# A change to a kernel

A Trainium2 kernel in raw Bass. Each change is traced through the code before it is run; then its result is given, and at the end why.

## The inputs

The reference program's inputs, by name, type and shape:

~~~text
x: float32 [64, 256, 256]
ctx_768: float32 [64, 77, 192]
L0_xattn_Wq: float32 [256, 512]
L0_xattn_Wk: float32 [192, 512]
L0_xattn_Wv: float32 [192, 512]
L0_xattn_Wo: float32 [512, 256]
L0_xattn_bo: float32 [256]
L0_ffn_sim_matrix: float32 [256, 16]
L0_ffn_gates: float32 [16]
L0_ffn_q_proj: float32 [16, 256, 64]
L0_ffn_k_proj: float32 [16, 256, 64]
L0_ffn_v_proj: float32 [16, 256, 64]
L0_ffn_o_proj: float32 [16, 64, 256]
~~~

## The kernel

This version passes the check below. Parts that the changes do not touch are left out, as marked.

~~~python
import concourse.bass as bass
from concourse import mybir
from concourse.alu_op_type import AluOpType as ALU
from contextlib import ExitStack
F32 = mybir.dt.float32
F32R = mybir.dt.float32r
U32 = mybir.dt.uint32
ACT = mybir.ActivationFunctionType
AX = mybir.AxisListType
def xattn_moe_kernel(nc, x, ctx_in, Wq, Wk, Wv, Wo, bo, sim_matrix, gates, q_proj, k_proj, v_proj, o_proj, out, rw_dram):
    B, T, C = x.shape
    NC, DC = ctx_in.shape[1:]
    P = 128
    NT = T // P
    CC = C // P
    INNER = Wq.shape[1]
    D = 64
    H = INNER // D
    HC = INNER // P
    GB = 3
# ... lines 21 to 25 left out
    PC = (HN + P - 1) // P
    REST = HN - (PC - 1) * P
    E = sim_matrix.shape[1]
    QKV = 3 * D
    EP = E // 2
    assert DC == P + D
    EPS = 1e-5
    TINY = 1e-12
    SCALE = D ** -0.5
    MASKED = -1e30
    BIG = 3e38
    A_ORDER = ("E0", "S0", "S1", "S2", "S3", "E1", "E2", "PT0", "PT1", "PT2", "E3", "M1", "XT", "M2", "M3", "Y", "L1", "L2")
# ... lines 38 to 44 left out
    SLOT = {job: slot for jobs in JOBS for slot, job in jobs.items()}
    OPENING = (("ct", 0), ("k", 0), ("k", 1), ("g", 0), ("g", 1), ("xT", 0), ("k", 2), ("g", 2), ("g", 3), ("k", 3), ("g", 4),
# ... lines 47 to 51 left out
    B_FILLS, B_BANKS = B_QKV + NT * EP, 3
    C_QK, C_S, C_PT, C_PV = 0, 1, 2, 3
    assert B_FILLS % B_BANKS == 0
    HB = H // 2
# ... lines 56 to 64 left out
    def at(per_batch, n, which):
        return per_batch * n + which + 1
    def on(n):
        return 0 <= n < B
    def job(i, slot):
        if slot not in JOBS[i % 3] or i < -1:
            return None
        kind, f = JOBS[i % 3][slot]
# ... lines 73 to 83 left out
        for at_step in range(-1, i + 1):
# ... lines 85 to 105 left out
    FIRST_Dblock = 6
# ... lines 107 to 110 left out
    with es:
        def sb(name, shape, dt=F32):
            return es.enter_context(nc.sbuf_tensor(name, shape, dt))
        def split(name, shape):
            return sb(name + "_hi", shape, F32R), sb(name + "_lo", shape, F32R)
        def sem(name):
            return es.enter_context(nc.semaphore(name))
        wq = sb("wq", [P, H, C], F32R)
# ... lines 119 to 122 left out
        wo2 = split("wo2", [P, EP, C])
        wsim = [t[:, :, 0:E] for t in wqkv]
        bo_all = sb("bo_all", [P, C])
        sig = sb("sig", [P, E])
        ident = sb("ident", [P, P])
        causal = sb("causal", [P, T])
        expo = sb("expo", [P, 2 * NT])
        iota = sb("iota", [P, E])
# ... lines 131 to 148 stand in the diff
        both = sb("both", [P, 2, 2, KP], F32R)
        only = sb("only", [P, 2, 2, KP], F32R)
        draft = sb("draft", [P, 2, 4 * C], F32R)
        gq = sb("gq", [P, HC, CC, 2, 2 * NC], F32R)
        uo = sb("uo", [P, PC, 2, C], F32R)
        s_max = sb("s_max", [P, 2 * NT, HB])
        pT_hi = sb("pT_hi", [P, PC * T], F32R)
        pT_lo = sb("pT_lo", [P, PC * T], F32R)
        pT = [w_[:, :].rearrange("p (a b) -> p a b", a=PC) for w_ in (pT_hi, pT_lo)]
        p_sum = sb("p_sum", [P, 2, 2, NT, HB])
# ... lines 159 to 183 left out
        x2n = mix[:, 2:2 + NT, :]
# ... lines 185 to 194 left out
        banks_b = [es.enter_context(nc.psum_tensor(f"bank_b{k}", [P, 512], F32)) for k in range(B_BANKS)]
        banks_c = [es.enter_context(nc.psum_tensor(f"bank_c{k}", [P, 512], F32)) for k in range(2)]
        def bank_a(slot):
            return banks_a[A_ORDER.index(slot) % A_BANKS]
        def first_bank(kind, f):
            return banks_a[OPENING.index((kind, f)) % A_BANKS]
        def bank_job(gm, kind, f):
# ... lines 202 to 209 stand in the diff
            return bank_a(f"PT{k}") if n else first_bank("pT", k)
        def bank_b(fill):
            return banks_b[fill % B_BANKS]
        def bank_y(n):
            return bank_a("Y") if n else banks_c[0]
        def bank_c(fill):
            return banks_c[{C_QK: 1, C_S: 0, C_PT: 1, C_PV: 0}[fill]]
        bank_rT = banks_c[0]
        def bank_y2(n, t):
            if n == B - 1:
                return (banks_c[1], banks_a[1])[t][:, 0:C]
            return (banks_a[0] if n == B - 2 else banks_c[1])[:, t * C:(t + 1) * C]
# ... lines 222 to 227 stand in the diff
        ct_fill, ct_hi, ct_evac = sem("ct_fill"), sem("ct_hi"), sem("ct_evac")
        kv_fill, kv_hi, kv_evac = sem("kv_fill"), sem("kv_hi"), sem("kv_evac")
        g_fill, g_hi, g_evac = sem("g_fill"), sem("g_hi"), sem("g_evac")
        u_fill, u_hi, u_evac = sem("u_fill"), sem("u_hi"), sem("u_evac")
        g_in, u_in = sem("g_in"), sem("u_in")
        draft_out = [sem(f"draft_out{k}") for k in range(FIRST_Dblock)]
        first_out = [sem(f"first_out{k}") for k in range(FIRST_Dblock)]
        wq_fill, wq_hi = sem("wq_fill"), sem("wq_hi")
        b_fill, b_hi, b_evac = sem("b_fill"), sem("b_hi"), sem("b_evac")
        rT_fill, y2_fill, y2_evac = sem("rT_fill"), sem("y2_fill"), sem("y2_evac")
        c_fill, c_hi, c_evac = sem("c_fill"), sem("c_hi"), sem("c_evac")
        x_in, ct_in, y_out = sem("x_in"), sem("ct_in"), sem("y_out")
# ... lines 240 to 246 stand in the diff
        top_ready, idx_ready = sem("top_ready"), sem("idx_ready")
        pool_step = sem("pool_step")
        g_ready, e_ready, w_ready, w_sum_ready = sem("g_ready"), sem("e_ready"), sem("w_ready"), sem("w_sum_ready")
        rw_ready, qkv_ready, v2_ready = sem("rw_ready"), sem("qkv_ready"), sem("v2_ready")
        rwT_ready, rwT_out, rw_all_in, aT2_ready = sem("rwT_ready"), sem("rwT_out"), sem("rw_all_in"), sem("aT2_ready")
# ... lines 252 to 269 stand in the diff
            eng.sem_inc(passed, 1)
        SP_COLS = EP * T // 2
# ... lines 272 to 274 left out
        E4 = E // 4
# ... lines 276 to 283 left out
        def output_piece(k):
            heads = slice(k * HB, (k + 1) * HB)
            hi = wo[:, heads, :].rearrange("p a b -> p (a b)")
# ... lines 287 to 291 left out
        def chunked_piece(dst, src, n):
            cols = n * src.shape[2]
            hi, lo = [t.rearrange("p a b -> p (a b)") for t in dst]
            return ([(lambda s: s[:, 0:cols].rearrange("p (a b) -> p a b", a=n), src)], [(hi, lambda s: s[:, 0:cols])],
                    [(lo, hi, lambda s: s[:, 0:cols])])
        def context_piece(dst, src):
            hi, lo = dst
# ... lines 299 to 303 left out
        wq_rows = rw_all[:, 0:EP // 2, :].rearrange("p a b -> p (a b)").rearrange("p (a i) -> p a i", a=CC)
# ... lines 305 to 316 left out
        STAGE = (0, 1, 2, 0, 1, 2, 0, 1, 2, 3, 4, 1, 3, 4, 1, 3)
# ... lines 318 to 322 left out
        @block.sync
        def _(sp):
# ... lines 325 to 332 stand in the diff
                rows = ctx_in[GB * gm:min(GB * gm + GB, B), :, :].rearrange("b k d -> (b k) d")
                for k in range(2):
                    keys = slice(k * TK, min((k + 1) * TK, rows.shape[0]))
                    count = keys.stop - keys.start
                    if count > 0:
                        sp.dma_start(ct[0:count, k, 0:DC], rows[keys, :]).then_inc(ct_in, 16)
                        sp.dma_start(ct[0:count, k, DC:2 * P], rows[keys, P:DC]).then_inc(ct_in, 16)
            def store_g(gm, f):
                sp.wait_ge(g_evac, at(H, gm, f))
# ... lines 342 to 346 left out
            def store_u(gm, f):
                hc, slot, at_k = f // 2, (H + f) % FIRST_Dblock, draft_of(gm, "u", f)
# ... lines 349 to 386 left out
            def store(n):
                if n < B - 1:
                    sp.wait_ge(y2_evac, at(1, n, 0))
                    sp.dma_start(out[n, :, :].rearrange("(t p) c -> p t c", p=P), y_tile(n)[:, :, :]).then_inc(y_out, 16)
                    return
                for t in range(NT):
                    sp.wait_ge(y2_evac, at(1, n, t))
                    sp.dma_start(out[n, t * P:(t + 1) * P, :], y[:, t, :]).then_inc(y_out, 16)
            load_ctx(0)
            def load_weights(pieces):
                for k in pieces:
                    held = [p for p in range(k) if STAGE[p] == STAGE[k]]
                    if held:
                        sp.wait_ge(wt_ready, held[-1] + 1)
                    elif STAGE[k] >= 3:
                        sp.wait_ge(wq_twice, 2 * CC)
                    for view, src in PIECES[k][0]:
# ... lines 404 to 416 stand in the diff
                    if kind == "g":
                        store_g(gm, f)
                    elif kind == "u":
                        store_u(gm, f)
            def step(i):
                if i % 3 == 2 and i // 3 + 3 < GROUPS:
                    load_ctx(i // 3 + 3)
                if i % 3 == 2 and on(i + 1):
                    load_u(i + 1)
                if on(i + 2):
                    load_g(i + 2)
                turn(i, "E1")
# ... lines 429 to 434 stand in the diff
                    load_u(i + 2)
                if on(i + 3):
# ... lines 437 to 461 left out
            turn(-1, "M1")
            turn(-1, "L1")
# ... lines 464 to 469 stand in the diff
            turn(0, "M1")
            load_weights((15,))
# ... lines 472 to 477 left out
            sp.wait_ge(y_out, 16 * (B - 1 + NT))
        @block.tensor
        def _(pe):
# ... lines 481 to 486 left out
            def freed(slot, i):
                for back in range(A_BANKS, 3 * len(A_ORDER), A_BANKS):
                    place = A_ORDER.index(slot) - back
                    held, at_step = A_ORDER[place % len(A_ORDER)], i + place // len(A_ORDER)
                    if held[:2] == "PT":
                        if on(at_step + 1) and at_step >= 0:
                            return pe.wait_ge(pt_evac, at(3, at_step + 1, int(held[2])))
# ... lines 494 to 512 stand in the diff
                else:
                    taken(f if kind == "ct" else 0, kind, f)
# ... lines 515 to 531 left out
                    else:
                        pe.wait_ge(b_evac, b_read(n - 1, fill - B_BANKS + B_FILLS))
# ... lines 534 to 546 stand in the diff
                pe.wait_ge(ct_in, 64 * full + 32 * (gm + 1 - full))
                for tile, count in tiles:
                    for k in range(2):
                        last = nc.tensor.transpose(bank_job(gm, "ct", 0)[:, k * KP + tile * TK:k * KP + tile * TK + count],
                                                   ct[0:count, tile, k * P:(k + 1) * P], ident[0:count, 0:count])
# ... lines 552 to 567 left out
            def j_g(gm, f):
                hc, cc = f // 2, f % 2
# ... lines 570 to 587 left out
            def a_s(n, j):
                half, t = j // 2, j % 2
# ... lines 590 to 600 left out
            def a_pT(n, k):
                if k == 0:
                    pe.wait_ge(p_ready, at(2, n, 1))
                for t, chunk in ([(0, c) for c in range(PC - 1)], [(t, PC - 1) for t in range(NT)], [(1, c) for c in range(PC - 1)])[k]:
                    rows, col = (REST, t) if chunk == PC - 1 else (P, chunk)
# ... lines 606 to 608 left out
            def a_y(n, t):
# ... lines 610 to 618 left out
                for chunk in range(PC):
                    rows = slice(0, REST if chunk == PC - 1 else P)
# ... lines 621 to 625 left out
            def query_weights():
                pe.wait_ge(wq_twice, 2 * CC)
                for k in range(HB):
                    for e in range(2):
                        for cc in range(CC):
                            last = nc.tensor.transpose((banks_b[1:3] + banks_c)[k][:, e * C + cc * P:e * C + (cc + 1) * P],
                                                       stage[1 + cc][:, (2 * k + e) * P:(2 * k + e + 1) * P], ident[:, :])
# ... lines 633 to 639 stand in the diff
                last.then_inc(b_fill, 1)
            def b_qkv(n, j):
                fill, ep, t = B_QKV + j, j // NT, j % NT
                ring_b(n, fill)
                weights(n, W_QKV + ep)
                if ep == 0:
                    if n == 0:
                        pe.wait_ge(sim_step, 5)
                    pe.wait_ge(b_evac, b_read(n, B_XT + t))
                lo = 0 if ep == 0 else E + 2 * ep * QKV
                cols = slice(lo, E + 2 * (ep + 1) * QKV)
                for cc in range(CC):
                    last = product(bank_b(fill)[:, 0:cols.stop - lo], part(x2T, slice(None), cc, slice(t * P, (t + 1) * P)),
                                   part(wqkv, slice(None), cc, cols), cc == 0, cc == CC - 1)
                last.then_inc(b_fill, 1)
# ... lines 655 to 690 left out
            def c_y(n, quarter):
                t, half = quarter // 2, quarter % 2
# ... lines 693 to 714 left out
            for k, (kind, f) in enumerate(OPENING):
# ... lines 716 to 724 left out
                    j_v(0, f)
                elif kind == "g":
# ... lines 727 to 739 stand in the diff
                    gm, kind, f = job(i, slot)
                    freed(slot, i)
# ... lines 742 to 751 left out
            def step(i):
                nxt, ahead, now, before, earlier = i + 2, i + 1, i, i - 1, i - 2
                def do(n, fn, *k):
                    if on(n):
                        fn(n, *k)
                def fill(slot, n, fn, *k):
                    if on(n):
                        freed(slot, i)
                        fn(n, *k)
# ... lines 761 to 788 left out
                turn(i, "E3")
                do(before, b_qkv, 15)
# ... lines 791 to 797 stand in the diff
                    c_y(B - 2, 0)
                    c_y(B - 2, 1)
# ... lines 800 to 834 left out
            for k in range(3):
                freed(f"PT{k}", 0)
                a_pT(1, k)
# ... lines 838 to 845 stand in the diff
            freed("Y", 0)
            a_y(1, 0)
# ... lines 848 to 853 left out
        def _(act):
            copy = ACT.Copy
            def split_weights(k):
                act.wait_ge(wt_in[STAGE[k]], 16 * loads_before(k))
                for hi, view in PIECES[k][1]:
                    last = nc.scalar.activation(hi, view(stage[STAGE[k]]), copy)
                last.then_inc(wt_hi, 1)
# ... lines 861 to 871 stand in the diff
                    act.wait_ge(pad_done, 2)
                src = bank_job(gm, "ct", 0)[:, 0:2 * KP].rearrange("p (a b) -> p a b", a=2)
                act.wait_ge(ct_fill, at(1, gm, 0))
                nc.scalar.activation(cT[0][:, 0, keys], src[:, 0, keys], copy)
                nc.scalar.activation(cT[0][0:D, 1, keys], src[0:D, 1, keys], copy)
                nc.scalar.activation(cT[1][D:P, 1, keys], src[D:P, 1, keys], copy).then_inc(ct_hi, 1)
            def stacks(src, k, cols):
# ... lines 879 to 881 left out
                nc.scalar.activation(both[0:D, k, 1, cols], src[D:P, cols], copy).then_inc(kv_hi, 1)
# ... lines 883 to 898 left out
            def draft_free(gm, kind, f):
                i, slot = step_of(gm, kind, f), SLOT[kind, f]
# ... lines 901 to 920 left out
            def first_g(f):
                slot = f % FIRST_Dblock
# ... lines 923 to 927 left out
                nc.scalar.activation(dst[:, 0, :, 1:GB], src[:, :, NC:KEYS].rearrange("p h (b k) -> p h b k", b=GB - 1), copy).then_inc(g_hi, 1)
            def j_u(gm, f):
# ... lines 930 to 932 left out
                else:
                    slot = (H + f) % FIRST_Dblock
                    act.wait_ge(first_out[slot], first_stored(H + f)[slot])
                    if f >= FIRST_Dblock and f % 2 == 0:
                        act.wait_ge(uo_rows[(f - FIRST_Dblock) // 2], 16 * len(first_rows(f - FIRST_Dblock)))
                    dst = first_dblock[slot][0:TK, :]
                dst = dst.rearrange("p (h l c) -> p l h c", h=2, l=2)
                nc.scalar.activation(dst[:, 0], bank_job(gm, "u", f)[0:TK, :].rearrange("p (h c) -> p h c", h=2), copy).then_inc(u_hi, 1)
            def a_exp(n, j):
                half, t = j // 2, j % 2
                act.wait_ge(s_max_ready, at(2 * NT, n, j))
# ... lines 944 to 950 stand in the diff
                if k == 1:
                    nc.scalar.activation(pT[0][0:REST, PC - 1, :], bank_pt(n, 1)[0:REST, 0:T], copy).then_inc(pt_hi, 1)
                else:
                    t = k // 2
                    nc.scalar.activation(pT[0][:, 0:PC - 1, t * P:(t + 1) * P],
                                         bank_pt(n, k)[:, :].rearrange("p (a b) -> p a b", a=PC - 1), copy).then_inc(pt_hi, 1)
            def b_xT(n, t):
                act.wait_ge(b_fill, b_at(n, B_XT + t))
                nc.scalar.activation(x2T[0][:, :, t * P:(t + 1) * P], bank_b(B_XT + t)[:, 0:CC * P].rearrange("p (a b) -> p a b", a=CC),
                                     copy).then_inc(b_hi, 1)
# ... lines 961 to 963 left out
            def b_first(n, t):
# ... lines 965 to 969 left out
                    act.wait_ge(qkv_ready, at(NT, n - 1, t))
                for e in range(2):
# ... lines 972 to 987 stand in the diff
                else:
# ... lines 989 to 995 stand in the diff
            def c_qk(n):
                src = bank_c(C_QK)[:, 0:T]
# ... lines 998 to 1000 left out
                nc.scalar.activation(q_rows[0:D, :], src[0:D, :], copy)
                nc.scalar.activation(k_hi[n][D:P, :], src[D:P, :], copy)
                nc.scalar.activation(q_stack[n][D:P, :], src[0:D, :], copy)
                nc.scalar.activation(k_stack[n][0:D, :], src[D:P, :], copy).then_inc(c_hi, 1)
            def c_exp(n):
                for t in range(NT):
                    keys = slice(t * P, t * P + (t + 1) * P)
                    act.wait_ge(c_evac, c_read(n, C_S) - NT + 1 + t)
                    nc.scalar.activation(p2[:, keys], p2[:, keys], ACT.Exp, bias=m2[:, t:t + 1], scale=-1.0,
                                         accum_out=p2_sum[:, 0, t:t + 1]).then_inc(p2_exp, 1)
# ... lines 1011 to 1022 left out
            def c_rw(n):
# ... lines 1024 to 1028 left out
                for k in range(2):
                    nc.scalar.dma_start(rw_all[k * D:(k + 1) * D, :, :],
                                        rw_dram[:, :].rearrange("(a k) t -> k a t", k=2)[k].partition_broadcast(D)).then_inc(rw_all_in, 16)
            def c_pv(n):
                act.wait_ge(c_fill, c_at(n, C_PV))
                nc.scalar.activation(aT2[:, :], bank_c(C_PV)[:, 0:T], copy).then_inc(aT2_ready, 1)
            def c_mix(n, j):
# ... lines 1036 to 1038 left out
                nc.scalar.activation(mixs[0][:, 2 * j:2 * j + 2, :], mix[:, 2 * j:2 * j + 2, :], copy).then_inc(mix_hi, 1)
            for kind, f in OPENING:
                if kind == "ct":
                    j_ct(f)
                    if f == 0:
                        split_weights(W_K)
                elif kind == "k":
# ... lines 1046 to 1052 stand in the diff
                    j_g(0, f)
                elif kind == "u":
                    j_u(0, f)
                elif kind == "xT":
                    a_xT(f)
                elif kind == "s":
# ... lines 1059 to 1066 stand in the diff
                    act.wait_ge(small_in, 48)
                    nc.scalar.activation(half_e[:, :], sig[:, :], ACT.Exp, scale=-1.0).then_inc(sig_step, 1)
            def turn(i, slot):
                if job(i, slot):
                    gm, kind, f = job(i, slot)
# ... lines 1072 to 1081 left out
            def step(i):
                nxt, ahead, now, before, earlier = i + 2, i + 1, i, i - 1, i - 2
                def do(n, fn, *k):
                    if on(n):
                        fn(n, *k)
# ... lines 1087 to 1093 left out
                turn(i, "E1")
                turn(i, "E2")
                do(ahead, a_pT, 0)
# ... lines 1097 to 1112 stand in the diff
                do(now, b_first, 1)
                turn(i, "L1")
                do(before, c_pv)
# ... lines 1116 to 1136 left out
            split_weights(9)
            turn(0, "E1")
            split_weights(10)
# ... lines 1140 to 1146 stand in the diff
            split_weights(12)
            a_xT(2)
# ... lines 1149 to 1157 left out
        def _(dve):
# ... lines 1159 to 1166 left out
            V.memset(q_rows.bitcast(F32)[D:P, :], 0.0).then_inc(pad_done, 1)
            def split_weights(k):
                dve.wait_ge(wt_hi, k + 1 if k < CC else k + 1 - CC)
                for lo, hi, view in PIECES[k][2]:
                    last = V.tensor_tensor(lo, view(stage[STAGE[k]]), hi.bitcast(F32), ALU.subtract)
# ... lines 1172 to 1182 stand in the diff
                    V.bn_stats(stats[k][:, t, :], src[:, t, :]).then_inc(ln_stats[k], 1)
                for t in range(NT):
                    dve.wait_ge(ln_stats[k], at(2 * NT, n, t))
                    apart(dve)
# ... lines 1187 to 1197 stand in the diff
                dve.wait_ge(x_in, 16 * (n + 1))
                ln_a(0, n, xt)
            def ln2_a(n):
                dve.wait_ge(y_evac, at(1, n, 0))
                ln_a(1, n, x2_tiles[n % 3])
            def b_norm(n, k):
                if k == 0:
                    dve.wait_ge(ln_pow[1], at(1, n, 0))
                    V.tensor_tensor(rn[:, 0, :], pow_out[1][:, 0, :], pow_out[1][:, 1, :], ALU.mult).then_inc(rn_step, 1)
# ... lines 1207 to 1209 left out
                else:
                    dve.wait_ge(rn_step, at(3, n, 1))
# ... lines 1212 to 1221 stand in the diff
                dve.wait_ge(ct_hi, at(1, gm, 0))
                for rows, k in ((slice(0, P), 0), (slice(0, D), 1)):
                    last = V.tensor_tensor(cT[1][rows, k, keys], src[rows, k, keys], cT[0].bitcast(F32)[rows, k, keys],
                                           ALU.subtract)
                last.then_inc(ct_evac, 1)
            def stacks(src, k, cols):
                for e, rows in enumerate((slice(0, D), slice(D, P))):
# ... lines 1229 to 1236 left out
            def first_g(f):
                src = bank_job(0, "g", f)[:, 0:2 * KP].rearrange("p (h x) -> p h x", h=2)
                hi, lo = [gq[:, f // 2, f % 2, k, :].rearrange("p (h k) -> p h k", h=2) for k in range(2)]
                V.tensor_tensor(lo, src[:, :, 0:NC], hi.bitcast(F32), ALU.subtract)
                dst = first_dblock[f % FIRST_Dblock][:, 0:GB * 4 * NC].rearrange("p (b l h k) -> p l h b k", b=GB, l=2, h=2)
                V.tensor_tensor(dst[:, 1, :, 1:GB], src[:, :, NC:KEYS].rearrange("p h (b k) -> p h b k", b=GB - 1),
                                dst[:, 0, :, 1:GB].bitcast(F32), ALU.subtract).then_inc(g_evac, 1)
            def j_g(gm, f):
# ... lines 1245 to 1250 left out
                V.tensor_tensor(dst[:, 1], src.rearrange("p h (b k) -> p h b k", b=GB), dst[:, 0].bitcast(F32),
                                ALU.subtract).then_inc(g_evac, 1)
            def j_u(gm, f):
                dve.wait_ge(u_hi, at(H, gm, f))
                dst = (dblock[draft_of(gm, "u", f)] if gm else first_dblock[(H + f) % FIRST_Dblock])[0:TK, :].rearrange("p (h l c) -> p l h c", h=2, l=2)
                V.tensor_tensor(dst[:, 1], bank_job(gm, "u", f)[0:TK, :].rearrange("p (h c) -> p h c", h=2), dst[:, 0].bitcast(F32),
                                ALU.subtract).then_inc(u_evac, 1)
# ... lines 1258 to 1264 stand in the diff
                    dve.wait_ge(p_ready, at(2, n - 1, half))
                V.reciprocal(p_sum[:, half, 1, :, :], p_sum[:, half, 0, :, :]).then_inc(p_sum_ready, 1)
            def a_pT(n, k):
                dve.wait_ge(pt_hi, at(3, n, k))
                if k == 1:
                    V.tensor_tensor(pT[1][0:REST, PC - 1, :], bank_pt(n, 1)[0:REST, 0:T], pT[0][0:REST, PC - 1, :].bitcast(F32),
                                    ALU.subtract).then_inc(pt_evac, 1)
                else:
                    cols = slice(k // 2 * P, (k // 2 + 1) * P)
                    V.tensor_tensor(pT[1][:, 0:PC - 1, cols], bank_pt(n, k)[:, :].rearrange("p (a b) -> p a b", a=PC - 1),
                                    pT[0][:, 0:PC - 1, cols].bitcast(F32), ALU.subtract).then_inc(pt_evac, 1)
            def a_y(n):
                dve.wait_ge(y_fill, at(1, n, 0))
                dve.wait_ge(xb_ready, at(1, n, 0))
                V.tensor_tensor(x2_tiles[n % 3][:, :, :].rearrange("p a b -> p (a b)"), bank_y(n)[:, :],
                                xb[:, :, :].rearrange("p a b -> p (a b)"), ALU.add).then_inc(y_evac, 1)
# ... lines 1281 to 1307 left out
            def b_qkv(n, j):
                fill, ep, t = B_QKV + j, j // NT, j % NT
                dve.wait_ge(b_fill, b_at(n, fill))
                for k in range(2):
                    e = 2 * ep + k
                    src = bank_b(fill)[:, k * QKV:(k + 1) * QKV]
                    if ep == 1:
                        dve.wait_ge(acc_opened, at(NT, n, t))
                    else:
                        dve.wait_ge(b_evac, b_read(n, fill - NT) - 1 + k)
                    V.scalar_tensor_tensor(acc[:, t, k, :], src, rw[:, t, e:e + 1], acc[:, t, k, :],
                                           ALU.mult, ALU.add).then_inc(b_evac, 1)
# ... lines 1320 to 1327 left out
            def c_s(n):
                dve.wait_ge(c_fill, c_at(n, C_S))
                apart(dve)
                for t in range(NT):
                    keys = slice(t * P, t * P + (t + 1) * P)
                    V.tensor_tensor_reduce(out=p2[:, keys], in0=bank_c(C_S)[:, keys], in1=causal[:, T - (t + 1) * P:T],
                                           scale=-SCALE, scalar=BIG, op0=ALU.add, op1=ALU.min,
                                           accum_out=m2[:, t:t + 1]).then_inc(c_evac, 1)
# ... lines 1336 to 1377 left out
            def step(i):
                nxt, ahead, now, before, earlier = i + 2, i + 1, i, i - 1, i - 2
                def do(n, fn, *k):
                    if on(n):
                        fn(n, *k)
# ... lines 1383 to 1410 left out
                do(before, b_qkv, 15)
                turn(i, "E3")
# ... lines 1413 to 1431 stand in the diff
                do(now, b_qkv, 3)
                do(before, c_mix, 0)
# ... lines 1434 to 1444 left out
            def sim_squares():
                dve.wait_ge(small_in, 48)
                V.tensor_tensor(sim_sq[:, :, :], sim_raw[:, :, :], sim_raw[:, :, :], ALU.mult).then_inc(sim_step, 1)
# ... lines 1448 to 1466 left out
            for kind, f in OPENING:
# ... lines 1468 to 1480 left out
                    if f == 7:
                        sim_squares()
# ... lines 1483 to 1488 stand in the diff
                    if f == 2:
                        sim_sums()
# ... lines 1491 to 1531 left out
            b_qkv(0, 3)
            split_weights(11)
# ... lines 1534 to 1541 stand in the diff
            a_y(1)
            turn(0, "L1")
# ... lines 1544 to 1549 left out
        def _(pool):
            G = nc.gpsimd
            CHAIN = 9
            G.memset(ident[:, :], 0.0).then_inc(pool_step, 1)
            G.memset(causal[:, :], 0.0).then_inc(pool_step, 1)
            G.iota(iota_i[:, :], pattern=[[1, E]], base=0, channel_multiplier=0).then_inc(pool_step, 1)
# ... lines 1556 to 1558 left out
            G.affine_select(out=causal[:, :], in_=causal[:, :], compare_op=ALU.is_ge, fill=MASKED, base=P,
                            pattern=[[-1, T]], channel_multiplier=1).then_inc(pool_step, 1)
            G.tensor_copy(iota[:, :], iota_i[:, :]).then_inc(pool_step, 1)
# ... lines 1562 to 1564 left out
            pool.wait_ge(wq_in, 16)
            for cc in range(CC):
                for r in range(2):
                    G.tensor_copy(stage[1 + cc][:, 0:SP_COLS].rearrange("p (h k d) -> p h k d", h=H, k=2)[:, :, r, :],
                                  wq_rows[:, cc, :].rearrange("p (h d) -> p h d", h=H)).then_inc(wq_twice, 1)
# ... lines 1570 to 1586 stand in the diff
                    pool.wait_ge(small_in, 48)
                else:
                    pool.wait_ge(y_evac, at(1, n - 1, 0))
                G.tensor_tensor(xb[:, :, :], xt[:, :, :], bo_all[:, :].unsqueeze(1).to_broadcast([P, NT, C]),
                                ALU.add).then_inc(xb_ready, 1)
            def b_route_1(n):
                pool.wait_ge(top_ready, at(4, n, 3))
                apart(pool)
                G.tensor_scalar(z_top[:, :], top[:, :, 0], 0.0, None, ALU.max).then_inc(pool_step, 1)
                G.tensor_scalar(g[:, :, :], z[:, :, :], 0.0, None, ALU.max).then_inc(pool_step, 1)
                G.tensor_scalar(busy[:, :], top[:, :, 0], 0.0, 2.0 * E, ALU.is_gt, ALU.mult).then_inc(pool_step, 1)
                G.tensor_scalar(act_on[:, :, :], z[:, :, :], 0.0, None, ALU.is_gt).then_inc(pool_step, 1)
                pool.wait_ge(pool_step, chain(n, 1))
                G.tensor_tensor(g[:, :, :], g[:, :, :], z_top[:, :].unsqueeze(2).to_broadcast([P, NT, E]),
                                ALU.subtract).then_inc(g_ready, 1)
# ... lines 1602 to 1655 left out
            def step(i):
                nxt, ahead, now, before, earlier = i + 2, i + 1, i, i - 1, i - 2
                def do(n, fn, *k):
                    if on(n):
                        fn(n, *k)
# ... lines 1661 to 1713 left out
~~~

## The check

Each version is built for the chip and then run in the instruction-level simulator with its race detector on. The run must end, and the outputs must be finite and agree with the reference within bounds. A version can fail by a data race, a semaphore race, a deadlock, NaN or inf, wrong values, a read of memory that it has not written, or a refusal by the build. The simulator fills memory that was never written with NaN and refuses most reads of bytes that still belong to an earlier tile.

## Change 1, to the kernel above

~~~diff
--- before.py
+++ after.py
@@ -131,18 +131,20 @@
         xt = sb("xt", [P, NT, C])
         xb = sb("xb", [P, NT, C])
         probs = sb("probs", [P, NT, HN])
-        xn = probs[:, :, :].rearrange("p t c -> p (t c)")[:, 0:NT * C].rearrange("p (t c) -> p t c", t=NT)
         x2_first = sb("x2_first", [P, NT, C])
         late_tiles = sb("late_tiles", [P, 2 * NT * C + T])
         x2_tiles = [x2_first, *[late_tiles[:, k * NT * C:(k + 1) * NT * C].rearrange("p (t c) -> p t c", t=NT) for k in range(2)]]
         aT2 = late_tiles[:, 2 * NT * C:]
+        x_cols, x_later = [probs[:, :, :].rearrange("p t c -> p (t c)")[:, s * CC * T:(s + 1) * CC * T] for s in range(2)]
+        TB = T // 32
+        x_first = x2_first[:, :, :].rearrange("p t c -> p (t c)")
         stats = [sb(f"stats{k}", [P, NT, 6]) for k in (1, 2)]
         mv = [sb(f"mv{k}", [P, NT, 2]) for k in (1, 2)]
         pow_in = [sb(f"pow_in{k}", [P, 2, NT]) for k in (1, 2)]
         pow_out = [sb(f"pow_out{k}", [P, 2, NT]) for k in (1, 2)]
         rn = sb("rn", [P, 3, NT])
-        minus = [sb(f"minus{k}", [P, NT]) for k in (1, 2)]
-        shift = [sb(f"shift{k}", [P, NT]) for k in (1, 2)]
+        minus = sb("minus", [P, NT])
+        shift = sb("shift", [P, NT])
         ct = sb("ct", [TK, 2, 2 * P])
         xT = split("xT", [P, CC, T])
         cT = split("cT", [P, 2, KP])
@@ -202,8 +204,8 @@
             if kind == "ct":
                 return first_bank(kind, gm) if gm < 2 else bank_a(SLOT[kind, f])
             return bank_a(SLOT[kind, f]) if gm else first_bank(kind, f)
-        def bank_xt(n):
-            return bank_a("XT") if n > 1 else first_bank("xT", n)
+        def x_blocks(n):
+            return x_first if n == 1 else x_later
         def bank_s(n, j):
             return bank_a(f"S{j}") if n > 1 else first_bank("s", 2 * NT * n + j)
         def bank_pt(n, k):
@@ -222,6 +224,7 @@
         def y_tile(n):
             return x2_tiles[n % 3] if n == B - 2 else y
         xt_fill, xt_hi, xt_evac = sem("xt_fill"), sem("xt_hi"), sem("xt_evac")
+        xt_in, s_top = sem("xt_in"), sem("s_top")
         s_fill = sem("s_fill")
         pt_fill, pt_hi, pt_evac = sem("pt_fill"), sem("pt_hi"), sem("pt_evac")
         y_fill, y_evac = sem("y_fill"), sem("y_evac")
@@ -240,7 +243,7 @@
         ln_stats = [sem(f"ln_stats{k}") for k in (1, 2)]
         ln_var = [sem(f"ln_var{k}") for k in (1, 2)]
         ln_pow = [sem(f"ln_pow{k}") for k in (1, 2)]
-        ln_done = [sem(f"ln_done{k}") for k in (1, 2)]
+        ln2_done, ln2_shift = sem("ln2_done"), sem("ln2_shift")
         rn_step = sem("rn_step")
         xb_ready = sem("xb_ready")
         s_max_ready, p_exp, p_sum_ready, p_ready = sem("s_max_ready"), sem("p_exp"), sem("p_sum_ready"), sem("p_ready")
@@ -252,18 +255,19 @@
         p2_exp, p2_sum_ready, p2_ready = sem("p2_exp"), sem("p2_sum_ready"), sem("p2_ready")
         mix_ready, mix_hi, mix_lo, last_lo = sem("mix_ready"), sem("mix_hi"), sem("mix_lo"), sem("last_lo")
         wq_in, wq_twice = sem("wq_in"), sem("wq_twice")
+        wq_sum, wq_mean_ready = sem("wq_sum"), sem("wq_mean_ready")
         consts, wt_in, wt_hi, wt_ready = sem("consts"), [sem(f"wt_in{k}") for k in range(5)], sem("wt_hi"), sem("wt_ready")
         small_in, sig_step, sim_step, sim_norm = sem("small_in"), sem("sig_step"), sem("sim_step"), sem("sim_norm")
         pad_done = sem("pad_done")
         uo_rows = [sem(f"uo_rows{k}") for k in range(HB)]
         acc_opened = sem("acc_opened")
-        ln_shift = [sem(f"ln_shift{k}") for k in (1, 2)]
         passed = sem("passed")
         setup = acc[:, :, :, :].rearrange("p a b c -> p (a b c)")
         ones = setup[:, 0:P]
         sim_raw, sim_sq = [setup[:, P + k * CC * E:P + (k + 1) * CC * E].rearrange("p (a b) -> p a b", a=CC) for k in range(2)]
         sim_n, half_e, iota_i = [setup[:, P + (2 * CC + k) * E:P + (2 * CC + k + 1) * E] for k in range(3)]
         iota_i = iota_i.bitcast(mybir.dt.int32)
+        wq_mean = setup[:, P + (2 * CC + 3) * E:P + (2 * CC + 3) * E + H]
         g_dram = nc.dram_tensor("g_dram", (GROUPS, GB, P, HC * CC * 2 * 2 * NC), F32, kind="Internal").ap()
         u_dram = nc.dram_tensor("u_dram", (GROUPS, GB, HN, 2 * C), F32, kind="Internal").ap()
         def apart(eng):
@@ -325,8 +329,14 @@
             def load_x(n):
                 if n:
                     sp.wait_ge(xb_ready, at(1, n - 1, 0))
-                    sp.wait_ge(ln_done[0], at(NT, n - 1, NT - 1))
+                    sp.wait_ge(ln_stats[0], at(2 * NT, n - 1, NT - 1))
                 sp.dma_start(xt[:, :, :], x[n, :, :].rearrange("(t p) c -> p t c", p=P)).then_inc(x_in, 16)
+            def load_blocks(n):
+                if n > 1:
+                    sp.wait_ge(pt_fill, at(3, n - 1, 2))
+                for k in range(4):
+                    sp.dma_start(x_blocks(n)[k * 32:(k + 1) * 32, :].rearrange("p (k c) -> p k c", k=TB),
+                                 x[n, :, :].rearrange("(k s) c -> s k c", s=32)[:, :, k * C // 4:(k + 1) * C // 4]).then_inc(xt_in, 16)
             def load_ctx(gm):
                 if gm:
                     sp.wait_ge(ct_fill, at(1, gm - 1, 0))
@@ -404,13 +414,15 @@
                         sp.dma_start(view(stage[STAGE[k]]), src).then_inc(wt_in[STAGE[k]], 16)
             load_weights(range(0, 1))
             load_x(0)
-            sp.dma_start(wq_rows[:, :, :], Wq.rearrange("(a p) i -> p a i", p=P)).then_inc(wq_in, 16)
+            sp.dma_start(wq_rows[:, :, :], Wq.rearrange("(p a) i -> p a i", a=CC)).then_inc(wq_in, 16)
             load_weights(range(3, 4))
+            load_blocks(0)
             load_ctx(1)
             load_weights(range(4, 6))
             sp.dma_start(sim_raw[:, :, :], sim_matrix.rearrange("(p a) e -> p a e", a=CC)).then_inc(small_in, 16)
             sp.dma_start(sig[:, :], gates.partition_broadcast(P)).then_inc(small_in, 16)
             sp.dma_start(bo_all[:, :], bo.partition_broadcast(P)).then_inc(small_in, 16)
+            load_blocks(1)
             def turn(i, slot):
                 if job(i, slot):
                     gm, kind, f = job(i, slot)
@@ -429,6 +441,8 @@
                 if on(i - 2):
                     store(i - 2)
                 turn(i, "E2")
+                if on(i + 2):
+                    load_blocks(i + 2)
                 turn(i, "E3")
                 turn(i, "M1")
                 if i % 3 != 1 and on(i + 2):
@@ -464,6 +478,7 @@
             turn(-1, "L2")
             load_weights((12,))
             turn(0, "E1")
+            load_blocks(2)
             load_weights((13,))
             load_weights((14,))
             turn(0, "E3")
@@ -494,19 +509,16 @@
                     elif held == "Y":
                         if on(at_step + 1) and at_step >= 0:
                             return pe.wait_ge(y_evac, at(1, at_step + 1, 0))
-                    elif held == "XT":
-                        if on(at_step + 2) and at_step >= 0:
-                            return pe.wait_ge(xt_evac, at(1, at_step + 2, 0))
                     elif held[0] == "S":
                         if on(at_step + 1) and at_step >= 1:
                             return pe.wait_ge(p_exp, at(2 * NT, at_step + 1, int(held[1])))
                     elif job(at_step, held):
                         return taken(*job(at_step, held))
-                return first_taken(*[held for held in OPENING if first_bank(*held) is bank_a(slot)][-1])
+                return first_taken(*[held for held in OPENING if held[0] != "xT" and first_bank(*held) is bank_a(slot)][-1])
             def first_taken(kind, f):
                 if kind == "xT":
-                    pe.wait_ge(xt_evac, at(1, f, 0))
-                elif kind == "s":
+                    return
+                if kind == "s":
                     pe.wait_ge(p_exp, at(2 * NT, f // (2 * NT), f % (2 * NT)))
                 elif kind == "pT":
                     pe.wait_ge(pt_evac, at(3, 0, f))
@@ -534,13 +546,6 @@
             def weights(n, piece):
                 if n == 0:
                     pe.wait_ge(wt_ready, piece + 1)
-            def a_xT(n):
-                pe.wait_ge(ln_done[0], at(NT, n, NT - 1))
-                for cc in range(CC):
-                    for t in range(NT):
-                        last = nc.tensor.transpose(bank_xt(n)[:, cc * T + t * P:cc * T + (t + 1) * P],
-                                                   xn[:, t, cc * P:(cc + 1) * P], ident[:, :])
-                last.then_inc(xt_fill, 1)
             def j_ct(gm):
                 tiles = ((0, TK), (1, KEYS - TK))
                 full = min(gm + 1, B // GB)
@@ -633,7 +638,7 @@
                     last.then_inc(wq_fill, 1)
             def b_xT(n, t):
                 ring_b(n, B_XT + t)
-                pe.wait_ge(ln_done[1], at(NT, n, NT - 1))
+                pe.wait_ge(ln2_done, at(NT, n, NT - 1))
                 for cc in range(CC):
                     last = nc.tensor.transpose(bank_b(B_XT + t)[:, cc * P:(cc + 1) * P],
                                                x2n[:, t, :].rearrange("p (q a) -> p a q", a=CC)[:, cc, :], ident[:, :])
@@ -727,13 +732,11 @@
                     j_g(0, f)
                 elif kind == "u":
                     j_u(0, f)
-                elif kind == "xT":
-                    a_xT(f)
                 elif kind == "s":
                     a_s(f // (2 * NT), f % (2 * NT))
                     if f == 1:
                         sim_norms()
-                else:
+                elif kind == "pT":
                     a_pT(0, f)
             def turn(i, slot):
                 if job(i, slot):
@@ -791,7 +794,6 @@
                 do(now, b_xT, 0)
                 do(now, b_xT, 1)
                 turn(i, "M1")
-                fill("XT", nxt, a_xT)
                 turn(i, "M2")
                 do(before, c_qk)
                 if i == B:
@@ -838,8 +840,6 @@
             b_qkv(0, 3)
             turn(0, "E3")
             turn(0, "M1")
-            freed("XT", 0)
-            a_xT(2)
             b_qkv(0, 4)
             turn(0, "M2")
             b_qkv(0, 5)
@@ -861,11 +861,16 @@
             def query_weights():
                 for k in range(HB):
                     act.wait_ge(wq_fill, k + 1)
-                    nc.scalar.activation(wq[:, 2 * k:2 * k + 2, :].rearrange("p a b -> p (a b)"), (banks_b[1:3] + banks_c)[k][:, :], copy,
-                                         scale=SCALE).then_inc(wq_hi, 1)
+                    act.wait_ge(wq_mean_ready, k + 1)
+                    for e in range(2):
+                        last = nc.scalar.activation(wq[:, 2 * k + e, :], (banks_b[1:3] + banks_c)[k][:, e * C:(e + 1) * C], ACT.Identity,
+                                                    bias=wq_mean[:, 2 * k + e:2 * k + e + 1])
+                    last.then_inc(wq_hi, 1)
             def a_xT(n):
                 act.wait_ge(xt_fill, at(1, n, 0))
-                nc.scalar.activation(xT[0][:, :, :].rearrange("p a b -> p (a b)"), bank_xt(n)[:, :], copy).then_inc(xt_hi, 1)
+                if n:
+                    act.wait_ge(s_fill, at(2 * NT, n - 1, 2 * NT - 1))
+                nc.scalar.activation(xT[0][:, :, :].rearrange("p a b -> p (a b)"), x_cols, copy).then_inc(xt_hi, 1)
             keys = slice(0, KEYS)
             def j_ct(gm):
                 if gm == 0:
@@ -944,7 +949,7 @@
                 for k in range(HB):
                     h = half * HB + k
                     last = nc.scalar.activation(probs[:, t, h * NC:(h + 1) * NC], bank_s(n, j)[:, k * NC:(k + 1) * NC], ACT.Exp,
-                                                bias=s_max[:, j, k:k + 1], accum_out=p_sum[:, half, 0, t, k:k + 1])
+                                                bias=s_max[:, j, k:k + 1], scale=pow_out[0][:, 0, t:t + 1], accum_out=p_sum[:, half, 0, t, k:k + 1])
                 last.then_inc(p_exp, 1)
             def a_pT(n, k):
                 act.wait_ge(pt_fill, at(3, n, k))
@@ -972,16 +977,6 @@
                     last = nc.scalar.activation(acc[:, t, e, :], bank_b(B_QKV + t)[:, E + e * QKV:E + (e + 1) * QKV], copy,
                                                 scale=rw[:, t, e:e + 1])
                 last.then_inc(acc_opened, 1)
-            def ln_b(k, n, src, dst):
-                act.wait_ge(ln_shift[k], at(1, n, 0))
-                for t in range(NT):
-                    nc.scalar.activation(dst[:, t, :], src[:, t, :], ACT.Identity, bias=shift[k][:, t:t + 1],
-                                         scale=pow_out[k][:, 0, t:t + 1]).then_inc(ln_done[k], 1)
-            def ln1_b(n):
-                if n:
-                    act.wait_ge(xt_fill, at(1, n - 1, 0))
-                    act.wait_ge(pt_fill, at(3, n - 1, 2))
-                ln_b(0, n, xt, xn)
             def ln2_b(n):
                 if n:
                     act.wait_ge(b_fill, b_at(n - 1, B_XT + 1))
@@ -989,7 +984,10 @@
                     act.wait_ge(wt_ready, 6 + 1)
                 if n > 1:
                     act.wait_ge(mix_lo, at(4, n - 2, 1))
-                ln_b(1, n, x2_tiles[n % 3], x2n)
+                act.wait_ge(ln2_shift, at(1, n, 0))
+                for t in range(NT):
+                    nc.scalar.activation(x2n[:, t, :], x2_tiles[n % 3][:, t, :], ACT.Identity, bias=shift[:, t:t + 1],
+                                         scale=pow_out[1][:, 0, t:t + 1]).then_inc(ln2_done, 1)
             def c_part(n, fill, dst, src):
                 act.wait_ge(c_fill, c_at(n, fill))
                 nc.scalar.activation(dst, src, copy).then_inc(c_hi, 1)
@@ -1046,7 +1044,6 @@
                     j_k(0, f)
                     if f == 1:
                         query_weights()
-                        ln1_b(0)
                 elif kind == "v":
                     j_v(0, f)
                 elif kind == "g":
@@ -1059,8 +1056,6 @@
                     a_exp(f // (2 * NT), f % (2 * NT))
                 elif kind == "pT":
                     a_pT(0, f)
-                    if f == 2:
-                        ln1_b(1)
                 for k in SPLIT_HI.get((kind, f), ()):
                     split_weights(k)
                 if (kind, f) == ("s", 3):
@@ -1097,16 +1092,15 @@
                 do(ahead, a_pT, 1)
                 do(before, c_rw)
                 do(ahead, a_pT, 2)
-                do(nxt, ln1_b)
                 turn(i, "E3")
                 do(now, b_xT, 0)
                 do(now, b_xT, 1)
                 turn(i, "M1")
-                do(nxt, a_xT)
                 do(before, c_qk)
                 turn(i, "M2")
                 do(before, c_exp)
                 do(now, b_exp)
+                do(nxt, a_xT)
                 turn(i, "M3")
                 do(now, b_first, 0)
                 do(before, c_pT)
@@ -1140,7 +1134,6 @@
             turn(0, "E2")
             for k in range(3):
                 a_pT(1, k)
-            ln1_b(2)
             split_weights(11)
             turn(0, "E3")
             turn(0, "M1")
@@ -1172,11 +1165,18 @@
                 last.then_inc(wt_ready, 1)
             def query_weights():
                 for k in range(HB):
+                    dve.wait_ge(wq_fill, k + 1)
+                    mean = wq_mean[:, 2 * k:2 * k + 2]
+                    V.tensor_reduce(mean, (banks_b[1:3] + banks_c)[k][:, :].rearrange("p (e c) -> p e c", e=2), AX.X, ALU.add,
+                                    negate=True).then_inc(wq_sum, 1)
+                    dve.wait_ge(wq_sum, k + 1)
+                    V.tensor_scalar(mean, mean, 1.0 / C, None, ALU.mult).then_inc(wq_mean_ready, 1)
+                for k in range(HB):
                     dve.wait_ge(wq_hi, k + 1)
                     for e, rows in enumerate((slice(D, P), slice(0, D))):
                         lo = wq[rows, 2 * k + e, :]
-                        last = V.scalar_tensor_tensor(lo, (banks_b[1:3] + banks_c)[k][rows, e * C:(e + 1) * C], SCALE, lo.bitcast(F32),
-                                                      ALU.mult, ALU.subtract)
+                        last = V.scalar_tensor_tensor(lo, (banks_b[1:3] + banks_c)[k][rows, e * C:(e + 1) * C],
+                                                      wq_mean[rows, 2 * k + e:2 * k + e + 1], lo.bitcast(F32), ALU.add, ALU.subtract)
                 last.then_inc(wt_ready, 2)
             def ln_a(k, n, src):
                 for t in range(NT):
@@ -1187,11 +1187,11 @@
                     V.bn_aggr(mv[k][:, t, :], stats[k][:, t, :]).then_inc(ln_stats[k], 1)
                 dve.wait_ge(ln_stats[k], at(2 * NT, n, 2 * NT - 1))
                 if n:
-                    dve.wait_ge(ln_shift[k], at(1, n - 1, 0))
-                V.tensor_scalar(minus[k][:, :], mv[k][:, :, 0], -1.0, None, ALU.mult).then_inc(ln_var[k], 1)
+                    dve.wait_ge(ln_pow[0] if k == 0 else ln2_shift, at(1, n - 1, 0))
                 if k == 0:
-                    V.tensor_scalar(pow_in[k][:, 0, :], mv[k][:, :, 1], EPS, None, ALU.add).then_inc(ln_var[k], 1)
-                else:
+                    V.tensor_scalar(pow_in[k][:, 0, :], mv[k][:, :, 1], EPS, float(D), ALU.add, ALU.mult).then_inc(ln_var[k], 1)
+                else:
+                    V.tensor_scalar(minus[:, :], mv[k][:, :, 0], -1.0, None, ALU.mult).then_inc(ln_var[k], 1)
                     V.tensor_scalar(pow_in[k][:, 0, :], mv[k][:, :, 1], EPS, None, ALU.add).then_inc(ln_var[k], 1)
                     V.tensor_scalar(pow_in[k][:, 1, :], mv[k][:, :, 1], float(C), None, ALU.mult).then_inc(ln_var[k], 1)
             def ln1_a(n):
@@ -1212,10 +1212,16 @@
                     V.reciprocal(rn[:, 2, :], rn[:, 1, :]).then_inc(rn_step, 1)
             def flat(pair, *at_):
                 return [t[at_].rearrange("p a b -> p (a b)") for t in pair]
+            def a_blocks(n):
+                dve.wait_ge(xt_in, 64 * (n + 1))
+                if n:
+                    dve.wait_ge(pt_fill, at(3, n - 1, 2))
+                V.transpose(x_cols.rearrange("p (a k s) -> p a k s", a=CC, k=TB),
+                            x_blocks(n).rearrange("p (k r a) -> p a k r", k=TB, a=CC)).then_inc(xt_fill, 1)
             def a_xT(n):
                 hi, lo = flat(xT, slice(None), slice(None), slice(None))
                 dve.wait_ge(xt_hi, at(1, n, 0))
-                V.tensor_tensor(lo, bank_xt(n)[:, :], hi.bitcast(F32), ALU.subtract).then_inc(xt_evac, 1)
+                V.tensor_tensor(lo, x_cols, hi.bitcast(F32), ALU.subtract).then_inc(xt_evac, 1)
             keys = slice(0, KEYS)
             def j_ct(gm):
                 src = bank_job(gm, "ct", 0)[:, 0:2 * KP].rearrange("p (a b) -> p a b", a=2)
@@ -1258,7 +1264,10 @@
             def a_s(n, j):
                 dve.wait_ge(s_fill, at(2 * NT, n, j))
                 V.tensor_reduce(s_max[:, j, :], bank_s(n, j)[:, 0:HB * NC].rearrange("p (a b) -> p a b", a=HB), AX.X, ALU.max,
-                                negate=True).then_inc(s_max_ready, 1)
+                                negate=True).then_inc(s_top, 1)
+                dve.wait_ge(ln_pow[0], at(1, n, 0))
+                dve.wait_ge(s_top, at(2 * NT, n, j))
+                V.tensor_scalar(s_max[:, j, :], s_max[:, j, :], pow_out[0][:, 0, j % 2:j % 2 + 1], None, ALU.mult).then_inc(s_max_ready, 1)
             def a_psum(n, half):
                 dve.wait_ge(p_exp, at(2 * NT, n, 2 * half + 1))
                 if n:
@@ -1413,19 +1422,20 @@
                 do(now, b_xT, 0)
                 do(now, b_xT, 1)
                 turn(i, "M1")
-                do(nxt, a_xT)
                 do(now, b_z, 0)
                 do(before, c_qk)
                 do(now, b_z, 1)
                 do(now, b_top)
                 do(now, b_index)
                 do(before, c_s)
+                do(nxt, a_blocks)
                 do(before, c_p)
                 if i == B:
                     c_y(B - 2)
                 do(now, b_wsum)
                 turn(i, "M2")
                 do(ahead, a_y)
+                do(nxt, a_xT)
                 turn(i, "M3")
                 do(before, c_pT)
                 do(now, b_qkv, 2)
@@ -1483,6 +1493,7 @@
                 elif kind == "u":
                     j_u(0, f)
                 elif kind == "xT":
+                    a_blocks(f)
                     a_xT(f)
                 elif kind == "s":
                     a_s(f // (2 * NT), f % (2 * NT))
@@ -1534,8 +1545,9 @@
             turn(0, "E3")
             turn(0, "M1")
             split_weights(12)
+            a_blocks(2)
+            b_qkv(0, 4)
             a_xT(2)
-            b_qkv(0, 4)
             turn(0, "M2")
             split_weights(13)
             b_qkv(0, 5)
@@ -1570,17 +1582,20 @@
             def chain(n, which):
                 return CHAIN * n + which + 1 + START
             def power(n, k):
-                pool.wait_ge(ln_var[k], at(k + 2, n, k + 1))
+                pool.wait_ge(ln_var[k], at(2 * k + 1, n, 2 * k))
                 m = (k + 1) * NT
                 src = pow_in[k][:, :, :].rearrange("p a b -> p (a b)")[:, 0:m]
                 dst = pow_out[k][:, :, :].rearrange("p a b -> p (a b)")[:, 0:m]
                 if n:
-                    pool.wait_ge(ln_done[k], at(NT, n - 1, NT - 1))
-                    if k == 1:
+                    if k == 0:
+                        pool.wait_ge(p_exp, at(2 * NT, n - 1, 2 * NT - 1))
+                    else:
+                        pool.wait_ge(ln2_done, at(NT, n - 1, NT - 1))
                         pool.wait_ge(rn_step, at(3, n - 1, 0))
                 G.tensor_tensor(dst, src, expo[:, 0:m], ALU.pow).then_inc(ln_pow[k], 1)
-                pool.wait_ge(ln_pow[k], at(1, n, 0))
-                G.tensor_tensor(shift[k][:, :], minus[k][:, :], pow_out[k][:, 0, :], ALU.mult).then_inc(ln_shift[k], 1)
+                if k == 1:
+                    pool.wait_ge(ln_pow[k], at(1, n, 0))
+                    G.tensor_tensor(shift[:, :], minus[:, :], pow_out[k][:, 0, :], ALU.mult).then_inc(ln2_shift, 1)
             def a_xb(n):
                 pool.wait_ge(x_in, 16 * (n + 1))
                 if n == 0:
~~~

### Trace

1. Hunks in order.
 - Buffers: `xn` goes. `x_cols` and `x_later` are two slices of `probs`, `x_first` is `x2_first`, and `minus`, `shift` become single tiles.
 - `bank_xt` becomes `x_blocks`. New semaphores are `xt_in`, `s_top`, `ln2_done`, `ln2_shift`, `wq_sum`, `wq_mean_ready`. `wq_mean` lies in `setup`, which is `acc`.
 - SP: `load_x` waits on `ln_stats[0]`. `load_blocks` is new (4 DMAs on `xt_in`). The `Wq` load uses `(p a)`, and blocks 0, 1, 2 and i+2 are placed.
 - PE: the "XT" fill, its `freed` arm and `a_xT` go. `first_taken` returns at once for "xT".
 - ACT: `query_weights` adds a bias, `a_xT` reads `x_cols`, `a_exp` gains a scale, `ln1_b` goes.
 - DVE: means in `query_weights`, `a_blocks`, a scaled `s_max`, new `ln_a` counts, new order of `a_xT`.
 - Pool: `power` gets new waits, and shift only for k=1.

2. Shapes. `bank_y` holds NT*C in 512 columns with T = 2P, so C=256, CC=2, T=256, NT=2, TB=8. `PC - 1` chunks of 128 fill 512, so PC=5 and HN>512. `probs` then has more than 1024 columns per partition. `x_cols` is 0:512 and `x_later` 512:1024, so both fit.

3. Is the transposed layout right? DMA k puts x[kk*32+s, k*64+c'] at partition k*32+s, column kk*64+c'. The view `"p (k r a) -> p a k r"` picks c'=2r+a. The Trainium skill's Vector page gives 32x32 blocks transposed independently. Partition k*32+r then gets x[kk*32+s, 2(k*32+r)+a] at column a*256+kk*32+s. So channel = 2p+a, time in order. `Wq.rearrange("(p a) i -> p a i", a=CC)` uses the same 2p+a, and both chunks agree. Both operands start at partition 0 in SBUF.

4. Is the arithmetic of the folded norm right? Rows of `wq` are transposed weights over C, so removing each row's mean equals centring x. The reduce negates the sum and `1.0 / C` scales it, giving -mean; ACT adds it to form hi, and DVE forms (src + mean) - hi. The scale is (D*(var+EPS))^-0.5 with `pow_in` times `float(D)`, which carries the old SCALE. The bias in `a_exp` is -max times the same positive scale, with t = `j % 2` in both places. The values agree.

5. Does `wq_mean` collide? `b_qkv` 15 is the last of NT*EP fills, so EP=8, E=16. It occupies 128+7*16=240 to 248, after `iota_i` (224:240) and inside 768 columns. PSUM: ACT reads bank k after `wq_mean_ready` k+1 while DVE reduces bank k+1. DVE returns to bank k only after `wq_hi` k+1. No two engines share a bank there.

6. Removed PE waits. In `freed`, "XT" now matches no named arm, and its place is only a candidate for `job`, so the scan goes back further. For "Y" (index 15, bank 0) back 3 is XT (12), back 6 is PT2 (9), where `pt_evac` is waited. The final fallback excludes "xT". In the opening, `first_taken` returns for "xT", which is sound if the loop still waits at the xT place for the older occupant. Lines 716 to 724 are left out, so this stays open.

7. Reuse of `probs`. Trip n=0: blocks go to `x_later`, transpose to `x_cols`, hi and lo follow. n=1: source is `x_first`, and `a_blocks` waits `pt_fill` 3, so PE has read batch 0's probs. n=2: `load_blocks` waits `pt_fill` 6 and so does `a_blocks`. ACT's `a_xT(1)` waits `s_fill` 4 before overwriting `xT`. Before the next `a_exp`, the maxima depend on S, which needs `xT`; the wait inside `a_s` on PE is left out. `a_y(0)` writes `x2_first` on the same DVE queue as `a_blocks(1)`, their order being in left-out lines.

8. Counts. `ln_var[0]` has one increment per batch, `at(1, n, 0)`; `ln_var[1]` three, `at(3, n, 2)`. `ln_stats[0]` value 4(n-1)+2 means both `bn_stats` are done, the last DVE reads of `xt`. `power(n, 0)` waits `p_exp` 4n, covering ACT's and DVE's reads of `pow_out[0]` for n-1. Its place in Pool's program is left out. At i=0, SP stops in `load_blocks(2)` for `pt_fill` 6. ACT serves pT(1) before `split_weights(11)`, and weights 12 are issued already, so no cycle appears.

9. Now `xt_in`. Can `dve.wait_ge(xt_in, 64 * (n + 1))` with n=0 be met by something other than blocks 0? Each batch adds 4 x 16 = 64. `load_blocks` waits only `if n > 1`, so batches 0 and 1 carry no wait of their own.
 SP order between them: `load_ctx(1)` waits `ct_fill` 1, a PE transpose of context. `load_weights(range(4, 6))`: STAGE[4]=1, held piece 1, waits `wt_ready` 2; STAGE[5]=2, held piece 2, waits `wt_ready` 3. Then come `small_in` loads without a wait, then `load_blocks(1)`.

10. Does `wt_ready` 3 imply that DVE passed its `xt_in` wait? Piece 0 gives 1 and `query_weights` gives 2. The opening has ("k", 1), then g 0 and g 1, then ("xT", 0). g needs `wq`, so `query_weights` comes before `a_blocks(0)`. Value 3 can therefore be reached with all four DMAs of blocks 0 still in flight and DVE not yet at its wait.
 The 64 can then be made of part of batch 0 and part of batch 1. The DMA page states that completion is not FIFO per issuing engine, and warns of exactly this: two DMAs in flight on one semaphore let a wait pass early. One queue on SP closes nothing.

11. Is this local? Blocks 2 wait `pt_fill` 6, which lies behind the use of blocks 1, and later batches are the same. `load_x(1)` waits on batch 0's statistics, hence on `x_in`. `ct_in` is guarded by `ct_fill`, and stages by `wt_ready`. Only the pair 0 and 1 on `xt_in` lacks an ordering, and no printed line supplies one. A consequence is that the transpose could read `x_later` unfinished, but the ambiguous wait comes first.

12. Weighing. Layout, algebra, `wq_mean` and the printed counts hold. Open places include the PE opening loop and Pool's order. The fault found rests on printed lines and exists on every schedule as missing order: the wait for 64 on `xt_in` can be met by different increments. The expected report is a semaphore race on `xt_in` at the first `a_blocks`.

Verdict before the run: it fails with a semaphore race (chance of passing: 17 in 100).

### Result

The version failed with a semaphore race.

~~~text
SemaphoreRace: SP (I-83) increments semaphore 103:xt_in from 64 to 80 and is not ordered after DVE (I-31752)'s wait for it >= 64, which can be met by SP (I-65) (incremented it to 16), SP (I-66) (incremented it to 32), SP (I-67) (incremented it to 48), SP (I-68) (incremented it to 64) and also by SP (I-66) (incremented it to 32), SP (I-67) (incremented it to 48), SP (I-68) (incremented it to 64) and this update: on hardware the wait may pass after either.
~~~

## Trying a fix

Steps 9 and 10 found it: I-65 to I-68 are the four DMAs of `load_blocks(0)`, I-83 is the first of `load_blocks(1)`, and its 64 to 80 can stand in for I-65's increment at `a_blocks(0)`. Alternating two semaphores separates the batches without delaying SP; from batch 2, `pt_fill` orders each reuse.

~~~diff
--- before.py
+++ after.py
@@ -225,5 +225,5 @@
             return x2_tiles[n % 3] if n == B - 2 else y
         xt_fill, xt_hi, xt_evac = sem("xt_fill"), sem("xt_hi"), sem("xt_evac")
-        xt_in, s_top = sem("xt_in"), sem("s_top")
+        xt_in, s_top = [sem(f"xt_in{k}") for k in range(2)], sem("s_top")
         s_fill = sem("s_fill")
         pt_fill, pt_hi, pt_evac = sem("pt_fill"), sem("pt_hi"), sem("pt_evac")
@@ -337,5 +337,5 @@
                 for k in range(4):
                     sp.dma_start(x_blocks(n)[k * 32:(k + 1) * 32, :].rearrange("p (k c) -> p k c", k=TB),
-                                 x[n, :, :].rearrange("(k s) c -> s k c", s=32)[:, :, k * C // 4:(k + 1) * C // 4]).then_inc(xt_in, 16)
+                                 x[n, :, :].rearrange("(k s) c -> s k c", s=32)[:, :, k * C // 4:(k + 1) * C // 4]).then_inc(xt_in[n % 2], 16)
             def load_ctx(gm):
                 if gm:
@@ -1214,5 +1214,5 @@
                 return [t[at_].rearrange("p a b -> p (a b)") for t in pair]
             def a_blocks(n):
-                dve.wait_ge(xt_in, 64 * (n + 1))
+                dve.wait_ge(xt_in[n % 2], 64 * (n // 2 + 1))
                 if n:
                     dve.wait_ge(pt_fill, at(3, n - 1, 2))
~~~

Each semaphore gains 64 per batch of its parity, so 64 * (n // 2 + 1) counts exactly its batches up to n. Batch n + 2 starts only after `pt_fill` of batch n + 1, which lies behind `a_blocks(n)`. No new wait is added and the changed wait's count is always reached, so no deadlock comes from the patch; it costs one semaphore. The remaining risk is a fault hidden behind the first, in the order of `x2_first`, in the PE opening or in Pool's left-out program. Chance of passing: 77 in 100.

The patched version passed the check.

The run confirms that two semaphores by parity remove the race and that the check finds no second fault; the patched version was not run on a chip. The patch cures the fault: each wait now counts only the DMAs of the batches of its own parity up to n, so batch 1 can no longer fill the count for batch 0. That the `pt_fill` of batch n + 1 lies behind `a_blocks(n)` rests in part on left-out lines, among them the waits in PE's `a_s`; the race detector reported nothing against it. It adds no wait, keeps the early load of batch 1, and gives up one semaphore. The same run passes the PE opening and Pool's order, though no run tested those hunks alone.

## Why change 1 failed

The rule: an increment that a wait does not count is safe when it is ordered after the wait, or after the increments that the wait counted. Here it was neither. The Trainium skill's DMA page gives the hazard: completion is not FIFO per issuing engine, and two DMAs in flight on one semaphore can let a wait pass early. Before the change the input came only through `x_in`, and `load_x` waited on `ln_done[0]` of the batch before. On a chip the failing version's `V.transpose` could read a part of `x_later` that has not landed, so harm is possible (not run).

The trace in hindsight. Steps 9 and 10 decided the case and hold: step 9 found no wait in `load_blocks` for n of 0 or 1, and step 10 showed that `wt_ready` 3 does not prove that DVE has passed its wait. Step 6 (PE opening loop), step 7 (the order of `a_y(0)` and the wait inside PE's `a_s`), step 8 (Pool's order) and part of step 10 (DVE's opening order) rested on left-out lines. The patched version keeps all of those places and passes, which settles them for the check only.

To carry over. When a change adds a DMA prefetch for two batches on one cumulative semaphore, look for an order that holds the second batch's DMAs behind the consumer's wait for the first, or behind the completion of the first batch's DMAs. If there is neither, the count is ambiguous even on a single queue.
